# A change to a kernel

A Trainium2 kernel in raw Bass. Each change is traced through the code before it is run; then its result is given, and at the end why.

## The inputs

From the reference program:

~~~python
kernel_name = 'mk_seq_postln_d2_jaxref_r8_0f54eb'
~~~

The reference program's inputs, by name, type and shape:

~~~text
L0_attn_x: float32 [1, 2048, 128]
L0_attn_W_dkv: float32 [128, 32]
L0_attn_W_uk: float32 [32, 512]
L0_attn_W_uv: float32 [32, 512]
L0_attn_W_dq: float32 [128, 64]
L0_attn_W_uq: float32 [64, 512]
L0_attn_W_qr: float32 [64, 256]
L0_attn_W_kr: float32 [128, 32]
L0_attn_W_out: float32 [512, 128]
L0_attn_idx_wq: float32 [128, 256]
L0_attn_idx_wk: float32 [128, 64]
L0_attn_idx_w: float32 [4]
L0_attn_raw_delta: float32 [16]
L0_ffn_w_router: float32 [128, 32]
L0_ffn_w_gate: float32 [32, 128, 128]
L0_ffn_w_up: float32 [32, 128, 128]
L0_ffn_w_down: float32 [32, 128, 128]
L1_attn_gate_W: float32 [1152, 128]
L1_attn_value_W: float32 [128, 128]
L1_attn_gamma: float32 [128]
L1_attn_beta: float32 [128]
L1_ffn_Wg: float32 [8, 128]
L1_ffn_W1: float32 [8, 128, 88]
L1_ffn_W3: float32 [8, 128, 88]
L1_ffn_W2: float32 [8, 88, 128]
L1_ffn_Ws1: float32 [128, 176]
L1_ffn_Ws3: float32 [128, 176]
L1_ffn_Ws2: float32 [176, 128]
~~~

## The kernel

This version passes the check below. Parts that the changes do not touch are left out, as marked.

~~~python
from contextlib import ExitStack
import numpy as np
import concourse.bass as bass
from concourse import mybir
F32 = mybir.dt.float32
BF16 = mybir.dt.bfloat16
F16 = mybir.dt.float16
U32 = mybir.dt.uint32
ALU = mybir.AluOpType
ACT = mybir.ActivationFunctionType
P = 128
L = 2048
D = 128
NT = L // P
CKV, CQ = 32, 64
NH, DH, DR = 8, 64, 32
# ... lines 17 to 22 left out
QB = 16
NB = P // QB
# ... lines 25 to 35 left out
NXB = 4
NEW = 5
ONE_HOT = (1, 2, 4)
KTM = max(ONE_HOT, default=0) + 1
KW = 3 * DR
GW = GPB * KW
RING_G, RING_X = 21, 3
RING = RING_G + RING_X
NVS, NOH = 7, 6
# ... lines 45 to 49 left out
ROLL = 32
E1, H1 = 8, 88
HID = (E1 + 2) * H1
NHB = -(-HID // P)
HLAST = HID - P * (NHB - 1)
BLOCKS = (NHB - 1,) + tuple(range(NHB - 1))
WR = 32
CH = 512
NCH = L // CH
TPC = CH // P
LN_EPS = 1e-5
SUM_EPS = 1e-20
def keys_of(t):
    return P if t == 0 else P * t + LW
def chunks_of(t):
    return -(-keys_of(t) // CH)
def ring_order(n):
    return sum(1 for m in range(n) if m // NB not in ONE_HOT)
def hot_order(n):
    return sum(1 for m in range(n) if m // NB in ONE_HOT)
def hot_tiles(n):
# ... lines 71 to 77 stand in the diff
def index_plan():
    items = [("sum", 1, c) for c in range(chunks_of(1))]
    for t in range(1, NT):
        nxt = chunks_of(t + 1) if t + 1 < NT else 0
        at = [TOP_STEPS if t == 1 else (c + 1) * TOP_STEPS // (nxt + 1) for c in range(nxt)]
        for k in range(TOP_STEPS):
            items.append(("top", t, k))
            items += [("sum", t + 1, c) for c in range(nxt) if at[c] == k + 1]
    def cost(item):
        kind, t, i = item
        if kind == "sum":
            return 3 * 1.16 * min(CH, keys_of(t) - CH * i) / 1000 + 0.2
        return (1.04 * keys_of(t) / 1000 + 0.07) if i < TOP_STEPS - 1 else 0.1
    other = (0.0, 0.9, 1.9, 1.3, 0.0, 0.6, 0.0, 0.8)
    def hot(n):
        return 0.25 * (n // NB + 1) + 0.2 if n // NB in ONE_HOT else 0.0
    def lay(level):
        plan, done_at, top_end, n, left = {}, {0: N0}, {0: N0}, N0 + 2, 0.0
        for item in items:
            m = chunk_base(item[1]) + item[2]
            first = N0
            if item[0] == "sum":
                first = done_at[m - 1] + 2 if n >= -6 else done_at[m - 2] + 2 if m >= 2 else N0
# ... lines 101 to 120 left out
    for t in range(2, NT):
        for c in range(chunks_of(t)):
            m = chunk_base(t) + c
            last = done_at[m] - 2
            first = max(last - 1, done_at[m - 2] if m >= 2 else N0, done_at[m - 1] - 2 if m >= 1 else N0)
# ... lines 126 to 147 left out
    row = np.arange(P)
# ... lines 149 to 178 left out
def program(nc, dram, out):
    with ExitStack() as ctx:
        def sb(name, shape, dt=F32):
            return ctx.enter_context(nc.sbuf_tensor(name, shape, dt))
        def sem(name):
            return ctx.enter_context(nc.semaphore(name))
# ... lines 185 to 200 left out
        xr = sb("xr", [P, NT, D])
# ... lines 202 to 210 left out
        w_vo = sb("w_vo", [CKV, NH, D])
# ... lines 212 to 222 left out
        at = 2 * NG * P - NT * (DR + CKV) - NT * P
# ... lines 224 to 233 left out
        QF = sb("QF", [P, NH, P])
# ... lines 235 to 238 left out
        KT = sb("KT", [P, 2, GPB, P])
        S = sb("S", [P, 2, NS])
        PR = sb("PR", [P, 4, 2 * P])
# ... lines 242 to 244 left out
        OT = ot_region[0:CKV, :].rearrange("p (a b q h) -> p a b q h", a=2, b=NB, q=QB)
# ... lines 246 to 248 left out
        xa = sb("xa", [P, D])
# ... lines 250 to 276 left out
                    for i in range(len(ONE_HOT))]
        w_value = kiT[:, 0:D]
        w_gates = kiT[:, D:D * (1 + NGATE)]
        EW = 3 * EG * D
        w_ex = [region[:, EW * i:EW * (i + 1)].rearrange("p (w e n) -> p w e n", w=3, e=EG)
                for region, i in ((qiT[:, :, :].rearrange("p a n -> p (a n)"), 0),
                                  (qiT[:, :, :].rearrange("p a n -> p (a n)"), 1),
                                  (R[:, :, :, :].rearrange("p a h n -> p (a h n)"), 0),
                                  (R[:, :, :, :].rearrange("p a h n -> p (a h n)"), 1),
                                  (tab[:, :, :, :].rearrange("p a t f -> p (a t f)"), 0))]
        w_up = xT[:, 0:2 * HID].rearrange("p (a n) -> p a n", a=2)
        w_down = cq_region[:, 0:NHB * D].rearrange("p (e n) -> p e n", e=NHB)
        gamma = cq_region[:, NHB * D:(NHB + 1) * D]
        beta = cq_region[:, (NHB + 1) * D:(NHB + 2) * D]
        w_g8 = cq_region[:, (NHB + 2) * D:(NHB + 2) * D + E1]
        at = (NHB + 2) * D + E1
        spread_f = cq_region[0:WR, at:at + (NHB - 1) * P // 2]
        ident_f = cq_region[:, at + (NHB - 1) * P // 2:at + (NHB - 1) * P // 2 + P // 2]
        psK = ctx.enter_context(nc.psum_tensor("psK", [P, CH], F32))
        psX = ctx.enter_context(nc.psum_tensor("psX", [P, CH], F32))
        psS = [ctx.enter_context(nc.psum_tensor(f"psS{i}", [P, CH], F32)) for i in range(2)]
        psP = ctx.enter_context(nc.psum_tensor("psP", [P, CH], F32))
# ... lines 299 to 304 stand in the diff
            k_t k_ev s_mm s_min p_exp p_t p_cp pv orec p_nrm o_cp v_ld
            y_mm bn ln_a x1_n x1d x1_t x1_cp lg_mm lg_e rt_a rt cum_mm lg_cp rte plc slots_ready ld_l1
            kb oh oh_mm vs_t vs_cp ix_w""".split()
        s = {n: sem("s_" + n) for n in names}
        s_we = [sem(f"s_we{i}") for i in range(NEW)]
        s_sct = [sem(f"s_sct{i}") for i in range(4)]
        s_g = [sem(f"s_g{i}") for i in range(RING)]
        s_ib = [sem(f"s_ib{i}") for i in range(2)]
        index_pairs, index_steps = index_plan()
        def load_experts(sp, k):
            for i, w in enumerate(("w_gate", "w_up", "w_down")):
                sp.dma_start(w_ex[k % NEW][:, i, :, :],
                             dram[w][EG * k:EG * (k + 1)].rearrange("e h f -> h e f")).then_inc(s_we[k % NEW], 16)
        def rotary_angles(eng, link, tmp, tables):
            cd = dlt[:, 6:7, 0:HALF].to_broadcast([P, NT, HALF])
            sd = dlt[:, 7:8, 0:HALF].to_broadcast([P, NT, HALF])
            for k in tables:
                c, sn = tab[:, 2 * k, :, :], tab[:, 2 * k + 1, :, :]
                for dst, a, b, op in ((2 * k, c, sn, ALU.subtract), (2 * k + 1, sn, c, ALU.add)):
                    link(eng.tensor_tensor(tmp[:, 0, :, :], a, cd, ALU.mult))
                    link(eng.tensor_tensor(tmp[:, 1, :, :], b, sd, ALU.mult))
                    link(eng.tensor_tensor(rot[:, dst, :, :], tmp[:, 0, :, :], tmp[:, 1, :, :], op))
        def proj_banks(c):
            return [psI[0], psI[1], psK, psX] if c == 0 else [psS[1], psP, psK, psX]
# ... lines 329 to 341 left out
        for region, view, parts in (
# ... lines 343 to 347 left out
                ("OT", ot_region[:, :], (("sl", 2 * CH), ("hd", 2 * CH))),
                ("OT, before", ot_region[:, :], (("hid", 2 * EG * C0), ("sil", 2 * EG * C0))),
# ... lines 350 to 359 left out
        second_sync, second_gpsimd, second_tensor, second_scalar, second_vector = second_part(nc, dram, out, ctx, sem, strips, dict(
            cst=cst, ident=ident, xr=xr, gm=gm, slot_out=slot_out, w_ex=w_ex, s_we=s_we, load_experts=load_experts,
# ... lines 362 to 364 left out
            again=again, banks=[psK, psX, psI[0], psI[1], psS[0], psP, psS[1], psM]))
        with nc.Block() as block:
            @block.sync
            def _(sp):
# ... lines 369 to 386 left out
                sp.dma_start(xr[:, :, :], dram["x"]).then_inc(s["ld_late"], 16)
# ... lines 388 to 495 left out
            def _(pe):
# ... lines 497 to 526 left out
                for h in range(2):
                    for i in range(8):
                        t = 8 * h + i
                        mm = pe.matmul([psS[0], psM][h][:, 64 * i:64 * i + 64], xT[:, P * t:P * (t + 1)], w_kv[:, :],
                                       start=True, stop=True, skip_group_check=True)
                    mm.then_inc(s["kv_mm"], 1)
# ... lines 533 to 539 left out
                for h in range(NH):
                    mm = pe.matmul(psP[0:CQ, CKV * h:CKV * (h + 1)], w_uqT[:, h, :], w_ukT[:, h, :],
                                   start=True, stop=True, skip_group_check=True)
                mm.then_inc(s["w_mm"], 1)
                for j in range(2):
                    pe.wait_ge(s["w_cp"], 1 + j)
                    for h in range(4):
                        mm = pe.matmul(psP[0:CKV, D * h:D * (h + 1)], w_uvT[:, 4 * j + h, :], w_out[:, 4 * j + h, :],
                                       start=True, stop=True, skip_group_check=True)
                    mm.then_inc(s["w_mm"], 1)
                def q_project(t):
# ... lines 551 to 555 left out
                    if t >= 1:
                        pe.wait_ge(s["q_cp"], 2 * t)
                    pe.matmul(psM[:, :], cqT[:, P * t:P * (t + 1)], w_q[:, :], start=True,
                              stop=True).then_inc(s["q_mm"], 1)
                def q_transpose(t, j):
# ... lines 561 to 563 left out
                    else:
                        pe.wait_ge(s["q_cp"], 2 * t + 1)
                    for h in range(4):
                        mm = pe.transpose(psM[:, P * h:P * (h + 1)], QF[:, 4 * j + h, :], ident)
                    mm.then_inc(s["q_t"], 1)
                def front(n):
# ... lines 570 to 573 left out
                    if n >= 1:
                        pe.wait_ge(s["k_ev"], n)
# ... lines 576 to 579 left out
                    for j in range(GPB):
                        mm = pe.transpose(psK[0:KW, P * j:P * (j + 1)], ring[ring_order(n) % RING][:, j, :], ident)
                    mm.then_inc(s["k_t"], 1)
                def front_one_hot(n):
                    t = n // NB
                    pe.wait_ge(s["k_ev"], n)
                    pe.wait_ge(s["kb"], 7)
                    for kt in range(t + 1):
                        o = hot_tiles(n) + kt
                        pe.wait_ge(s["oh"], o + 1)
                        for part in range(3):
                            mm = pe.matmul(psK[0:KW, :], key_part[part][:, kt, :], one_hot[o % NOH],
                                           start=(kt == 0 and part == 0), stop=(kt == t and part == 2),
                                           skip_group_check=True)
                        mm.then_inc(s["oh_mm"], 1)
                def values_transpose(n):
                    for j in range(GPB):
                        mm = pe.transpose(psS[n % 2][:, 2 * P + CKV * j:2 * P + CKV * (j + 1)], KT[2 * DR:3 * DR, n % 2, j, :],
                                          ident[2 * DR:3 * DR, 2 * DR:3 * DR])
                    mm.then_inc(s["vs_t"], 1)
                def rank_transpose():
                    pe.wait_ge(s["rope"], 12)
                    pe.transpose(PX[0:2 * DR, 0:NSEL], rank_tab[0:NSEL, :, :, :].rearrange("p a k f -> p (a k f)"),
# ... lines 603 to 614 stand in the diff
                    qb = Q[:, t % 2, QB * b:QB * (b + 1), :].rearrange("p q h -> p (q h)")
                    for j in range(GPB):
                        pe.matmul(ps[32 * j:32 * j + 32, 0:P], qb[0:KW, 32 * j:32 * j + 32], KT[0:KW, n % 2, j, :],
                                  start=True, stop=True, skip_group_check=True)
                    w0 = PAD if t == 0 and b < 4 else P * t + QB * b
                    pe.matmul(ps[:, P:NS], qb[2 * DR:, :], klocT[2 * DR:, w0:w0 + WIN],
                              start=True, stop=True, skip_group_check=True).then_inc(s["s_mm"], 1)
                def p_transpose(n):
                    if n >= 1:
                        pe.wait_ge(s["p_cp"], n)
                    if n >= 2:
                        pe.wait_ge(s["o_cp"], n - 1)
                    if n // NB not in ONE_HOT:
                        keep_warm(psP, WARM_P if n + LAG_T < NT * NB else WARM_T)
                    pe.wait_ge(s["p_nrm"], n + 1)
                    for i in range(2):
                        mm = pe.transpose(psP[:, P * i:P * (i + 1)], PR[:, n % 4, P * i:P * (i + 1)], ident)
                    mm.then_inc(s["p_t"], 1)
                def weighted(n):
                    t, b = divmod(n, NB)
                    pe.wait_ge(s["p_cp"], n + 1)
                    pe.wait_ge(s["v_ld"], 16 * (5 + t))
                    if n >= 1:
                        pe.wait_ge(s["o_cp"], n)
                    o = psP[0:CKV, 2 * P:3 * P]
                    pe.matmul(o, V[:, t % 2, b, :], PT[0:WIN, n % 2, P:2 * P], start=True, stop=False,
                              skip_group_check=True)
                    if t in ONE_HOT:
                        pe.wait_ge(s["vs_cp"], hot_order(n) + 1)
                    for j in range(GPB):
                        rows = vs[hot_order(n) % NVS][:, j, :] if t in ONE_HOT \
                            else ring[ring_order(n) % RING][:, j, 2 * DR:]
                        mm = pe.matmul(o[:, 32 * j:32 * j + 32], rows,
                                       PT[:, n % 2, 32 * j:32 * j + 32], start=False, stop=(j == GPB - 1),
                                       skip_group_check=True)
# ... lines 650 to 662 stand in the diff
                    pe.wait_ge(s["x1_cp"], t + 1)
                    pe.matmul(PX[:, 0:E0], x1T[:, :], w_router[:, :], start=True, stop=True,
                              skip_group_check=True).then_inc(s["lg_mm"], 1)
                def cumulate(t):
                    pe.wait_ge(s["rt"], 5 * t + 4)
                    pe.matmul(PX[:, E0:2 * E0], cst[:, C_TRI:C_TRI + P], onehot[:, :], start=True, stop=False,
                              skip_group_check=True)
                    pe.matmul(PX[:, E0:2 * E0], ones, ohsum[:, :], start=False, stop=True,
                              skip_group_check=True).then_inc(s["cum_mm"], 1)
                for n in range(N0, N1):
                    st, b = divmod(n, NB)
                    if n > NT * NB:
                        keep_warm(psK, 2 if n < NT * NB + NB else 3)
                    if 0 <= n - LAG_T < NT * NB:
                        p_transpose(n - LAG_T)
                    if 0 <= n - LAG_W < NT * NB:
                        weighted(n - LAG_W)
                    if n == 1:
                        rank_transpose()
                    if 0 <= n < NT * NB:
                        front(n)
                    if 0 <= n - LAG_S < NT * NB:
                        scores(n - LAG_S)
                    if n == -NB:
                        for i in range(NT // 4):
                            if i == 0:
                                pe.wait_ge(s["lrot"], 2)
                                pe.wait_ge(s["lat_row"], 4)
                                pe.wait_ge(s["zeroed"], 5)
                            if i >= 2:
                                pe.wait_ge(s["lT_cp"], i - 1)
                            for j in range(4):
                                pe.transpose([psK, psP][i % 2][:, P * j:P * (j + 1)], lrow[:, 4 * i + j, :],
                                             ident).then_inc(s["lT"], 1)
                    for t, u in index_pairs.get(n, ()):
                        index_pair(t, u)
                    if 0 <= st + 1 < NT:
                        if b == 4:
                            q_transpose(st + 1, 0)
                        if b == 5:
# ... lines 703 to 717 stand in the diff
                def relu_pair(t, u):
                    c, pair = u // 2, u % 2
                    w = min(CH, keys_of(t) - CH * c)
                    m = 2 * chunk_base(t) + u
                    if m // 2 >= 2:
                        act.wait_ge(s["comb"], 3 * (m // 2 - 1))
                    for i in range(2):
                        act.wait_ge(s["i_mm"], 2 * m + i + 1)
                        act.activation(R[:, (m // 2) % 2, 2 * pair + i, 0:w], psI[i][:, 0:w],
                                       ACT.Relu).then_inc(s["i_relu"], 1)
                    if pair == 0:
                        if c == 0 and t >= 2:
                            act.wait_ge(s["topk"], TOP_STEPS * (t - 1))
                        act.wait_ge(s["i_relu"], 2 * m + 1)
                        act.activation(SC[:, t % 2, CH * c:CH * c + w], R[:, (m // 2) % 2, 0, 0:w], ACT.Copy,
                                       scale=w_i[:, 0:1]).then_inc(s["i_first"], 1)
                act.wait_ge(s["ld_raw"], 16)
                act.activation(dlt[:, 0, :], raw[:, :], ACT.Exp, scale=-1.0).then_inc(s["rope_a"], 1)
                act.wait_ge(s["rope"], 3)
                act.activation(dlt[:, 3, :], dlt[:, 2, :], ACT.Sin).then_inc(s["rope_a"], 1)
                act.activation(dlt[:, 4, :], dlt[:, 2, :], ACT.Sin, scale=0.5).then_inc(s["rope_a"], 1)
# ... lines 739 to 756 left out
                for dst, lat in ((grow, DR), (lrow, 2 * DR)):
                    for h in range(2):
                        src = [psS[0], psM][h][:, :].rearrange("p (t d) -> p t d", d=64)[:, :, DR:]
# ... lines 760 to 769 left out
                for j in range(2):
                    act.wait_ge(s["w_mm"], 2 + j)
                    act.activation(w_vo[:, 4 * j:4 * j + 4, :].rearrange("p h d -> p (h d)"), psP[0:CKV, :],
# ... lines 773 to 789 left out
                def q_evac(t, j):
# ... lines 791 to 793 left out
                    act.activation(Q[:, t % 2, :, 4 * j:4 * j + 4].rearrange("p q h -> p h q"),
                                   psM[:, :].rearrange("p (h q) -> p h q", h=4), ACT.Copy).then_inc(s["q_cp"], 1)
# ... lines 796 to 807 left out
                def k_copy(n):
# ... lines 809 to 813 left out
                    act.activation(KT[0:KW, n % 2, :, :].rearrange("p g i -> p (g i)"), psK[0:KW, :],
                                   ACT.Copy).then_inc(s["k_ev"], 1)
                def values_copy(n):
# ... lines 817 to 823 left out
                    act.activation(vs[m % NVS].rearrange("p j n -> p (j n)"), psS[n % 2][:, 2 * P:3 * P], ACT.Copy
                                   ).then_inc(s["vs_cp"], 1)
                def rank_copy():
# ... lines 827 to 829 left out
                    act.activation(rank_t[0:2 * DR, :], PX[0:2 * DR, 0:NSEL], ACT.Copy).then_inc(s["w_cp"], 1)
# ... lines 831 to 835 left out
                def o_copy(n):
                    t, b = divmod(n, NB)
                    act.wait_ge(s["pv"], n + 1)
                    if b == 0 and t >= 2:
                        act.wait_ge(s["y_mm"], t - 1)
                    act.activation(OT[:, t % 2, b, :, :].rearrange("p q h -> p (q h)"), psP[0:CKV, 2 * P:3 * P],
                                   ACT.Copy).then_inc(s["o_cp"], 1)
                def norm_scale(t):
                    act.wait_ge(s["bn"], 3 * t + 3)
# ... lines 845 to 848 left out
                def x1_copy(t):
                    act.wait_ge(s["x1_n"], t + 1)
                    act.activation(xr[:, t, :], x1[:, t % 4, :], ACT.Copy, scale=2.0).then_inc(s["x1d"], 1)
                    act.wait_ge(s["x1_t"], t + 1)
                    act.activation(x1T[:, :], PX, ACT.Copy).then_inc(s["x1_cp"], 1)
                def gate_exp(t):
                    act.wait_ge(s["rt"], 5 * t + 1)
                    act.activation(rex[:, :], rlog[:, :], ACT.Exp, bias=rsm[:, 0:1],
                                   accum_out=rsm[:, 1:2]).then_inc(s["lg_e"], 1)
                for n in range(N0, N1):
                    st, b = divmod(n, NB)
                    if 0 <= n - LAG_N < NT * NB:
                        p_norm(n - LAG_N)
                    if 0 <= n - LAG_E < NT * NB:
                        exps(n - LAG_E)
                        if (n - LAG_E) // NB in ONE_HOT:
                            values_copy(n - LAG_E)
                    if 0 <= n - LAG_T < NT * NB:
                        p_copy(n - LAG_T)
                    if 0 <= n - LAG_W < NT * NB:
                        o_copy(n - LAG_W)
                    if n == 2:
                        rank_copy()
                    for t, u in index_pairs.get(n - 1, ()):
                        relu_pair(t, u)
                    if 0 <= n < NT * NB:
                        k_copy(n)
                    if n == -NB:
                        for i in range(NT // 4):
                            act.wait_ge(s["lT"], 4 * i + 4)
                            act.activation(klocT[2 * DR:, PAD + CH * i:PAD + CH * (i + 1)], [psK, psP][i % 2][2 * DR:, :],
                                           ACT.Copy).then_inc(s["lT_cp"], 1)
                    if 0 <= st + 1 < NT:
                        if b == 1:
                            q_softplus(st + 1)
                        if b == 3:
                            q_copies(st + 1)
                        if b == 5:
                            q_evac(st + 1, 0)
                        if b == 6:
                            q_evac(st + 1, 1)
# ... lines 890 to 899 stand in the diff
                def combine(t, c):
                    w = min(CH, keys_of(t) - CH * c)
                    m = chunk_base(t) + c
                    dst = SC[:, t % 2, CH * c:CH * c + w]
                    dve.wait_ge(s["i_first"], m + 1)
                    dve.wait_ge(s["i_relu"], 4 * (m + 1))
                    for h in range(1, NIH):
                        if h > 1:
                            dve.wait_ge(s["comb"], 3 * m + h - 1)
                        dve.scalar_tensor_tensor(out=dst, in0=R[:, m % 2, h, 0:w], scalar=w_i[:, h:h + 1], in1=dst,
                                                 op0=ALU.mult, op1=ALU.add).then_inc(s["comb"], 1)
                def index_mask(t):
                    dve.wait_ge(s["comb"], 3 * chunk_base(t + 1))
                    lo = keys_of(t) - P
                    m = C_IM0 if t == 0 else C_IM
                    dst = SC[:, t % 2, lo:lo + P]
                    dve.tensor_tensor(dst, dst, cst[:, m:m + P], ALU.add).then_inc(s["im"], 1)
                def topk_step(t, k):
                    r, what = divmod(k, 3)
                    a = SC[:, t % 2, 0:keys_of(t)]
                    if k == 0:
# ... lines 921 to 946 left out
                link(dve.tensor_scalar(dlt[:, 0, :], dlt[:, 0, :], 1.0, None, ALU.add))
                link(dve.reciprocal(dlt[:, 1, :], dlt[:, 0, :]))
                link(dve.tensor_scalar(dlt[:, 2, :], dlt[:, 1, :], float(-2 * np.pi), float(np.pi),
                                       ALU.mult, ALU.add))
                dve.wait_ge(s["rope_a"], 3)
                link(dve.tensor_tensor(dlt[:, 5, :], dlt[:, 4, :], dlt[:, 4, :], ALU.mult))
                link(dve.tensor_scalar(dlt[:, 6, :], dlt[:, 5, :], 2.0, -1.0, ALU.mult, ALU.add))
                link(dve.tensor_scalar(dlt[:, 7, :], dlt[:, 3, :], -1.0, None, ALU.mult))
                for h in range(2):
                    dve.wait_ge(s["kv_mm"], h + 1)
                    kr = [psS[0], psM][h][:, :].rearrange("p (t d) -> p t d", d=64)[:, :, 0:DR]
                    dve.tensor_scalar(kmu[:, 8 * h:8 * h + 8, :], kr, 30.0, None, ALU.min).then_inc(s["mu"], 1)
                for h in range(2):
# ... lines 960 to 962 left out
                    kr = [psS[0], psM][h][:, :].rearrange("p (t d) -> p t d", d=64)[:, :, 0:DR]
# ... lines 964 to 976 left out
                for k, (a, b, op) in enumerate(((cr, sr, ALU.subtract), (sr, cr, ALU.add))):
# ... lines 978 to 986 left out
                for i, (a, b, op) in enumerate(((m1, m2, ALU.subtract), (m2, m1, ALU.add))):
# ... lines 988 to 998 left out
                def q_rotate(t, part):
# ... lines 1000 to 1020 left out
                    dve.tensor_tensor(QF[:, :, o + HALF:o + DR], ts[:, :, 0, :], tc[:, :, 1, :],
                                      ALU.add).then_inc(s["q_chain"], 1)
# ... lines 1023 to 1042 left out
                def key_rank(n):
# ... lines 1044 to 1049 left out
                    dve.tensor_tensor(to, src, rank_t[0:KW, None, :].to_broadcast([KW, QB, NSEL]),
                                      ALU.mult).then_inc(s["k_ev"], 1)
# ... lines 1052 to 1059 left out
                    dve.tensor_tensor(key_rest, src, hi, ALU.subtract).then_inc(s["kb"], 1)
                    dve.wait_ge(s["kb"], 3)
                    dve.tensor_copy(mid, key_rest).then_inc(s["kb"], 1)
                    dve.wait_ge(s["kb"], 4)
                    dve.tensor_tensor(key_rest, key_rest, mid, ALU.subtract).then_inc(s["kb"], 1)
                    dve.wait_ge(s["kb"], 5)
                    dve.tensor_copy(lo, key_rest).then_inc(s["kb"], 1)
                    dve.wait_ge(s["kb"], 6)
                    for v in key_part:
                        ins = dve.tensor_copy(v[:, :, 0:DR], v[:, :, DR:2 * DR])
                    ins.then_inc(s["kb"], 1)
                def s_minimum(n):
                    t, b = divmod(n, NB)
                    dve.wait_ge(s["s_mm"], n + 1)
                    if n >= 2:
                        dve.wait_ge(s["p_exp"], n - 1)
                    m = C_MASK0 if t == 0 and b < 4 else C_MASK
                    dve.tensor_tensor_reduce(out=S[:, n % 2, :], in0=psS[n % 2][:, 0:NS], in1=cst[:, m:m + NS],
                                             scale=1.0, scalar=3.0e38, op0=ALU.add, op1=ALU.min,
                                             accum_out=nmin[:, n % 2:n % 2 + 1]).then_inc(s["s_min"], 1)
                def row_inverse(n):
                    dve.wait_ge(s["p_exp"], n + 1)
# ... lines 1082 to 1090 stand in the diff
                    dve.bn_aggr(out=mv[:, 0, :], in_=stats[:, 0, :]).then_inc(s["bn"], 1)
                def normalize(t):
                    dve.wait_ge(s["ln_a"], 2 * t + 2)
                    if t >= 4:
                        dve.wait_ge(s_sct[t % 4], 16 * (t // 4))
                        dve.wait_ge(s["x1d"], t - 3)
                        dve.wait_ge(s["x1_cp"], t - 3)
                    dve.tensor_scalar(x1[:, t % 4, :], xa[:, :], mv[:, 0, 0:1], lnv[:, 1, 0:1], ALU.subtract,
                                      ALU.mult).then_inc(s["x1_n"], 1)
                def route(t):
                    dve.wait_ge(s["lg_mm"], t + 1)
                    if t >= 1:
                        dve.wait_ge(s["lg_e"], t)
                    dve.tensor_copy(rlog[:, :], PX[:, 0:E0]).then_inc(s["lg_cp"], 1)
                    dve.wait_ge(s["lg_cp"], t + 1)
                    dve.max(out=r8[:, :], in_=rlog[:, :]).then_inc(s["rt_a"], 1)
                    dve.wait_ge(s["rt_a"], 4 * t + 1)
                    dve.tensor_scalar(rsm[:, 0:1], r8[:, 0:1], -1.0, None, ALU.mult).then_inc(s["rt"], 1)
                    dve.max_index(out=r8i[:, :], in_max=r8[:, :], in_values=rlog[:, :]).then_inc(s["rt"], 1)
                    dve.wait_ge(s["rt"], 5 * t + 2)
                    dve.tensor_copy(rsm[:, 2:3], r8i[:, 0:1]).then_inc(s["rt"], 1)
                    dve.wait_ge(s["rt"], 5 * t + 3)
                    dve.tensor_scalar(onehot[:, :], cst[:, C_IOTA:C_IOTA + E0], rsm[:, 2:3], None,
                                      ALU.is_equal).then_inc(s["rt"], 1)
                def place(t):
                    dve.wait_ge(s["cum_mm"], t + 1)
                    dve.tensor_tensor(ohsum[:, :], ohsum[:, :], onehot[:, :], ALU.add).then_inc(s["rt"], 1)
                    dve.tensor_tensor_reduce(out=rjunk[:, :], in0=PX[:, E0:2 * E0], in1=onehot[:, :], scale=1.0,
                                             scalar=0.0, op0=ALU.mult, op1=ALU.add,
                                             accum_out=rsm[:, 3:4]).then_inc(s["rte"], 1)
                    dve.wait_ge(s["rte"], t + 1)
                    dve.wait_ge(s["lg_e"], t + 1)
                    dve.tensor_scalar(rsm[:, 4:5], rsm[:, 3:4], float(C0), None, ALU.is_le).then_inc(s["rt_a"], 1)
                    dve.reciprocal(rsm[:, 5:6], rsm[:, 1:2]).then_inc(s["rt_a"], 1)
                    dve.scalar_tensor_tensor(out=rsm[:, 6:7], in0=rsm[:, 2:3], scalar=float(C0), in1=rsm[:, 3:4],
                                             op0=ALU.mult, op1=ALU.add).then_inc(s["rt_a"], 1)
                    dve.wait_ge(s["rt_a"], 4 * t + 4)
                    dve.tensor_tensor(gm[:, t:t + 1], rsm[:, 5:6], rsm[:, 4:5], ALU.mult).then_inc(s["plc"], 1)
                    dve.tensor_scalar(rsm[:, 7:8], rsm[:, 4:5], -2.0 * NSLOT, 2.0 * NSLOT - 1.0, ALU.mult,
                                      ALU.add).then_inc(s["plc"], 1)
                    dve.tensor_scalar(slot_out[:, t:t + 1], rsm[:, 6:7], -1.0, float(NSLOT - 1), ALU.add,
                                      ALU.min).then_inc(s["plc"], 1)
                    dve.wait_ge(s["plc"], 3 * (t + 1))
                    dve.tensor_tensor(slot_in[:, t:t + 1], rsm[:, 6:7], rsm[:, 7:8],
                                      ALU.add).then_inc(s["slots_ready"], 1)
                for n in range(N0, N1):
                    st, b = divmod(n, NB)
                    if 0 <= n + 1 < NT * NB:
# ... lines 1139 to 1144 stand in the diff
                        split_keys()
                    if 0 <= n < NT * NB and n // NB in ONE_HOT:
                        key_rank(n)
                    if 0 <= st + 1 < NT:
                        if b == 1:
                            q_min(st + 1)
                        if b == 2:
                            q_rotate(st + 1, 0)
# ... lines 1153 to 1160 stand in the diff
                            if i == chunks_of(t) - 1:
# ... lines 1162 to 1174 stand in the diff
    w_value, w_gates, w_up, w_down = k["w_value"], k["w_gates"], k["w_up"], k["w_down"]
    gamma, beta, w_g8 = k["gamma"], k["beta"], k["w_g8"]
    spread, ident16 = k["spread"], k["ident16"]
    bank = k["banks"]
    GC = EG * C0
    xb = m["xb"].rearrange("p (a e n) -> p a e n", a=NXB, e=EG)
    yb = m["yb"].rearrange("p (a e n) -> p a e n", a=2, e=EG)
    xbT = m["xbT"].rearrange("p (a n) -> p a n", a=2)
    hid = m["hid"].rearrange("p (a n) -> p a n", a=2)
    sil = m["sil"].rearrange("p (a n) -> p a n", a=2)
    yg = m["yg"].rearrange("p (t n) -> p t n", t=NT)
    x2 = m["x2"].rearrange("p (t n) -> p t n", t=NT)
    x2T, vT = m["x2T"], m["vT"]
    sig = m["sig"].rearrange("p (a n) -> p a n", a=4)
    acc, tmp = m["acc"], (m["tmp"], m["tmp2"])
    x3 = m["x3"].rearrange("p (a t n) -> p a t n", a=2, t=TPC)
    x3T = m["x3T"].rearrange("p (a n) -> p a n", a=2)
    sl = m["sl"].rearrange("p (a n) -> p a n", a=2)
    hd = [m["hd"][:, 0:CH], m["hd"][:, CH:2 * CH], m["hd2"]]
    wT = m["wT"][0:WR, :].bitcast(BF16)
    n1 = m["n1"].rearrange("p (t n) -> p t n", t=TPC)
    s2 = m["s2"].rearrange("p (t n) -> p t n", t=TPC)
    accf = m["accf"].rearrange("p (t n) -> p t n", t=TPC)
    res = m["res"].rearrange("p (t n) -> p t n", t=TPC)
    def sb(name, shape, dt=F32):
        return ctx.enter_context(nc.sbuf_tensor(name, shape, dt))
# ... lines 1201 to 1215 left out
    names = """xbt xbt_cp gate up silu hid y_mm y_cp z ln pool_r x2_n x2_t x2_cp v_mm v_cp wrap
# ... lines 1217 to 1229 left out
    def second_sync(sp):
# ... lines 1231 to 1242 left out
        for g in range(NXB, NEG):
            load_slots(g)
            if g < NEG - 1:
                sp.wait_ge(s["y_mm"], g - NXB + 1)
# ... lines 1247 to 1251 left out
    def second_gpsimd(pool):
# ... lines 1253 to 1263 left out
        def root(n_stats):
            pool.wait_ge(s["ln"], n_stats)
            pool.tensor_scalar(rstd[:, :], mv[:, :, 1], LN_EPS, None, ALU.add).then_inc(s["pool_r"], 1)
# ... lines 1267 to 1272 left out
        for c in range(NCH):
            pool.tensor_tensor(x2[:, TPC * c:TPC * (c + 1), :], x2[:, TPC * c:TPC * (c + 1), :],
                               beta[:, None, :].to_broadcast([P, TPC, D]), ALU.add).then_inc(s["x2b"], 1)
        seen = 8 * NCH
        for j in range(-1, NCH + 1):
# ... lines 1278 to 1280 left out
            if j + 1 < NCH:
# ... lines 1282 to 1289 left out
                pool.tensor_tensor(s2, n1, x2[:, TPC * c:TPC * (c + 1), :], ALU.add).then_inc(s["lnp"], 1)
                seen += 8
                root(seen)
    def second_tensor(pe):
# ... lines 1294 to 1300 left out
        def expert_transpose(g):
# ... lines 1302 to 1304 left out
            for e in range(EG):
                mm = pe.transpose(bank[g % 2][:, C0 * e:C0 * (e + 1)], xb[0:C0, g % NXB, e, :],
                                  ident[0:C0, 0:C0])
            mm.then_inc(s["xbt"], 1)
        def expert_up(g):
# ... lines 1310 to 1313 left out
            for e in range(EG):
                mm = pe.matmul(expert_gate[g % 2][:, C0 * e:C0 * (e + 1)], w_ex[g % NEW][:, 0, e, :],
                               xbT[:, g % 2, C0 * e:C0 * (e + 1)], start=True, stop=True, skip_group_check=True)
            mm.then_inc(s["gate"], 1)
            if g >= 2:
                pe.wait_ge(s["hid"], g - 1)
            for e in range(EG):
                mm = pe.matmul(expert_linear[g % 2][:, C0 * e:C0 * (e + 1)], w_ex[g % NEW][:, 1, e, :],
                               xbT[:, g % 2, C0 * e:C0 * (e + 1)], start=True, stop=True, skip_group_check=True)
            mm.then_inc(s["up"], 1)
        def expert_down(g):
# ... lines 1325 to 1327 left out
            for e in range(EG):
                mm = pe.matmul(bank[4 + g % 2][0:C0, D * e:D * (e + 1)], hid[:, g % 2, C0 * e:C0 * (e + 1)],
                               w_ex[g % NEW][:, 2, e, :], start=True, stop=True, skip_group_check=True)
            mm.then_inc(s["y_mm"], 1)
# ... lines 1332 to 1340 left out
        for c in range(NCH):
# ... lines 1342 to 1345 left out
            for t in range(TPC):
                mm = pe.transpose(bank[c % 2][:, P * t:P * (t + 1)], x2[:, TPC * c + t, :], ident)
            mm.then_inc(s["x2_t"], 1)
# ... lines 1349 to 1368 left out
        def mixed_transpose(c):
# ... lines 1370 to 1373 left out
            for t in range(TPC):
                mm = pe.transpose(bank[0][:, P * t:P * (t + 1)], acc[:, P * t:P * (t + 1)], ident)
            mm.then_inc(s["o_t"], 1)
        def x3_transpose(c):
# ... lines 1378 to 1380 left out
            for t in range(TPC):
                mm = pe.transpose(bank[0][:, P * t:P * (t + 1)], x3[:, c % 2, t, :], ident)
            mm.then_inc(s["x3_t"], 1)
        def route_logits(c):
            pe.wait_ge(s["x3_cp"], c + 1)
            for t in range(TPC):
                mm = pe.matmul(bank[1][:, E1 * t:E1 * (t + 1)], x3T[:, c % 2, P * t:P * (t + 1)], w_g8,
                               start=True, stop=True, skip_group_check=True)
            mm.then_inc(s["lg_mm"], 1)
# ... lines 1390 to 1401 left out
        def weights_transpose(c):
# ... lines 1403 to 1407 left out
            for t in range(TPC):
                mm = pe.matmul(bank[1][0:WR, P * t:P * (t + 1)], wsplit[:, t, :], ident16,
                               start=True, stop=True, skip_group_check=True)
            mm.then_inc(s["wt_mm"], 1)
# ... lines 1412 to 1418 left out
        def ffn_down(c, i):
# ... lines 1420 to 1427 left out
            for t in range(TPC):
                mm = pe.matmul(bank[6][:, D * t:D * (t + 1)], hd[n % 3][0:rows, P * t:P * (t + 1)],
                               w_down[0:rows, BLOCKS[i], :], start=(i == 0 and t == 0), stop=(i == NHB - 1),
                               skip_group_check=True)
            mm.then_inc(s["d_mm"], 1)
# ... lines 1433 to 1453 left out
    def second_scalar(act):
# ... lines 1455 to 1459 left out
        def expert_store(g):
            act.wait_ge(s["y_mm"], g + 1)
# ... lines 1462 to 1519 left out
    def second_vector(dve):
# ... lines 1521 to 1526 left out
        for g in range(NEG):
# ... lines 1528 to 1531 left out
            if g >= 2:
                dve.wait_ge(s["y_mm"], g - 1)
            dve.tensor_tensor(hid[:, g % 2, :], sil[:, g % 2, :], (bank[3], bank[7])[g % 2][:, 0:GC],
                              ALU.mult).then_inc(s["hid"], 1)
        for c in range(NCH):
            dve.wait_ge(s_yg[c], at_yg[c] + 16 * TPC)
            for i in range(TPC):
                t = TPC * c + i
                dve.scalar_tensor_tensor(out=yg[:, t, :], in0=yg[:, t, :], scalar=gm[:, t:t + 1],
                                         in1=xr[:, t, :], op0=ALU.mult, op1=ALU.add).then_inc(s["z"], 1)
# ... lines 1542 to 1583 left out
        def mix(c, g):
# ... lines 1585 to 1588 left out
            dve.tensor_tensor(acc, acc, tmp[g % 2], ALU.add).then_inc(s["acc_done"], 1)
# ... lines 1590 to 1618 left out
        def route_top(c):
            b = 14 * c
            dve.wait_ge(s["lexp"], c + 1)
            dve.tensor_reduce(lsum[:, :], lg[:, :, :], mybir.AxisListType.X, ALU.add).then_inc(s["rt"], 1)
# ... lines 1623 to 1637 left out
        def route_weights(c):
            b = 14 * c
            dve.tensor_tensor(den[:, 0, :], t8[:, :, 0], t8[:, :, 1], ALU.add).then_inc(s["rt"], 1)
            dve.wait_ge(s["rt"], b + 9)
            dve.tensor_scalar(den[:, 0, :], den[:, 0, :], SUM_EPS, None, ALU.add).then_inc(s["rt"], 1)
# ... lines 1643 to 1653 left out
            dve.tensor_tensor(oh[:, 0, :, :], oh[:, 0, :, :], oh[:, 1, :, :], ALU.add).then_inc(s["wts"], 1)
# ... lines 1655 to 1687 left out
        def accumulate(c):
# ... lines 1689 to 1692 left out
            dve.tensor_tensor(accf, src, x3[:, c % 2, :, :], ALU.add).then_inc(s["dacc"], 1)
# ... lines 1694 to 1806 left out
~~~

## The check

Each version is built for the chip and then run in the instruction-level simulator with its race detector on. The run must end, and the outputs must be finite and agree with the reference within bounds. A version can fail by a data race, a semaphore race, a deadlock, NaN or inf, wrong values, a read of memory that it has not written, or a refusal by the build. The simulator fills memory that was never written with NaN and refuses most reads of bytes that still belong to an earlier tile.

## Change 1, to the kernel above

~~~diff
--- before.py
+++ after.py
@@ -71,7 +71,7 @@
     return sum(m // NB + 1 for m in range(n) if m // NB in ONE_HOT)
 def chunk_base(t):
     return sum(chunks_of(u) for u in range(t))
-N0, N1 = -2 * NB, NT * NB + 2 * NB
+N0, N1 = -2 * NB, NT * NB + 2 * NB + 3
 INDEX_END = NB * (NT - 2) - -1
 START_ROOM = 1.1
 TOP_STEPS = 12
@@ -299,6 +299,7 @@
         psI = [ctx.enter_context(nc.psum_tensor(f"psI{i}", [P, CH], F32)) for i in range(2)]
         psM = ctx.enter_context(nc.psum_tensor("psM", [P, CH], F32))
         PX = psX[:, 0:P]
+        PY = psS[1][:, 3 * P:4 * P]
         names = """ld_cst ld_tab ld_x ld_x2 ld_w ld_raw ld_late zeroed zslots kv_mm
             w_mm w_cp kproj kproj_cp rope_p lat_row key_l mu lrot kr_out val_out g_rot lT lT_cp rope rope_a
             i_mm i_relu i_first comb im topk idx_ready q_mm q_e q_chain qf_a q_t q_cp
@@ -603,12 +604,17 @@
                                  ident[0:NSEL, 0:NSEL]).then_inc(s["w_mm"], 1)
                 def scores(n):
                     t, b = divmod(n, NB)
-                    pe.wait_ge(s["k_ev"], n + 1)
-                    pe.wait_ge(s["q_cp"], 2 * t + 2)
                     if n >= 2:
                         pe.wait_ge(s["s_min"], n - 1)
                     if n >= 2 and (n - 2) // NB in ONE_HOT:
                         pe.wait_ge(s["vs_cp"], hot_order(n - 2) + 1)
+                    if b == 1 and t >= 2:
+                        pe.wait_ge(s["bn"], 3 * (t - 2) + 1)
+                    if b == NB - 1 and t >= 1:
+                        out_project(t - 1)
+                        pe.wait_ge(s["y_mm"], t)
+                    pe.wait_ge(s["k_ev"], n + 1)
+                    pe.wait_ge(s["q_cp"], 2 * t + 2)
                     if t in ONE_HOT:
                         values_transpose(n)
                     ps = psS[n % 2]
@@ -650,13 +656,15 @@
                     mm.then_inc(s["pv"], 1)
                 def out_project(t):
                     pe.wait_ge(s["o_cp"], NB * (t + 1))
-                    if t >= 1:
-                        pe.wait_ge(s["rte"], t)
+                    if t == NT - 1:
+                        pe.wait_ge(s["bn"], 3 * t)
                     for h in range(NH):
-                        mm = pe.matmul(PX, OT[:, t % 2, :, :, h].rearrange("p b q -> p (b q)"), w_vo[:, h, :],
+                        mm = pe.matmul(PY, OT[:, t % 2, :, :, h].rearrange("p b q -> p (b q)"), w_vo[:, h, :],
                                        start=(h == 0), stop=(h == NH - 1), skip_group_check=True)
                     mm.then_inc(s["y_mm"], 1)
                 def x1_transpose(t):
+                    if t >= 1:
+                        pe.wait_ge(s["rte"], t)
                     pe.wait_ge(s["x1_n"], t + 1)
                     pe.transpose(PX, x1[:, t % 4, :], ident).then_inc(s["x1_t"], 1)
                 def router(t):
@@ -703,15 +711,15 @@
                             q_transpose(st + 1, 1)
                     if 0 <= st + 2 < NT and b == 7:
                         q_project(st + 2)
+                    if n == NB * (NT + 1):
+                        out_project(NT - 1)
                     if 0 <= st - 2 < NT:
-                        if b == 0:
-                            out_project(st - 2)
-                        if b == 3:
+                        if b == 5:
                             x1_transpose(st - 2)
-                        if b == 5:
+                        if b == 7:
                             router(st - 2)
-                        if b == 7:
-                            cumulate(st - 2)
+                    if 0 <= st - 3 < NT and b == 1:
+                        cumulate(st - 3)
                 second_tensor(pe)
             @block.scalar
             def _(act):
@@ -890,10 +898,10 @@
                     if 0 <= st - 2 < NT:
                         if b == 2:
                             norm_scale(st - 2)
-                        if b == 4:
+                        if b == 6:
                             x1_copy(st - 2)
-                        if b == 6:
-                            gate_exp(st - 2)
+                    if 0 <= st - 3 < NT and b == 1:
+                        gate_exp(st - 3)
                 second_scalar(act)
             @block.vector
             def _(dve):
@@ -1082,9 +1090,10 @@
                     if n >= 2:
                         dve.wait_ge(s["p_nrm"], n - 1)
                     dve.reciprocal(rinv[:, n % 2:n % 2 + 1], psumr[:, n % 4:n % 4 + 1]).then_inc(s["orec"], 1)
-                def add_and_stats(t):
+                def add_inputs(t):
                     dve.wait_ge(s["y_mm"], t + 1)
-                    dve.tensor_tensor(xa[:, :], PX, xr[:, t, :], ALU.add).then_inc(s["bn"], 1)
+                    dve.tensor_tensor(xa[:, :], PY, xr[:, t, :], ALU.add).then_inc(s["bn"], 1)
+                def row_stats(t):
                     dve.wait_ge(s["bn"], 3 * t + 1)
                     dve.bn_stats(out=stats[:, 0, :], in_=xa[:, :]).then_inc(s["bn"], 1)
                     dve.wait_ge(s["bn"], 3 * t + 2)
@@ -1139,6 +1148,8 @@
                         g_rotate(n + 1)
                     if 0 <= n - LAG_M < NT * NB:
                         s_minimum(n - LAG_M)
+                    if b == 1 and 0 <= st - 2 < NT:
+                        add_inputs(st - 2)
                     if 0 <= n - LAG_R < NT * NB:
                         row_inverse(n - LAG_R)
                     if n == 1:
@@ -1153,8 +1164,10 @@
                         if b == 3:
                             q_rotate(st + 1, 1)
                     if 0 <= st - 2 < NT:
-                        if b == 6:
-                            route(st - 2)
+                        if b == 3:
+                            normalize(st - 2)
+                    if 0 <= st - 3 < NT and b == 0:
+                        route(st - 3)
                     for kind, t, i in index_steps.get(n, ()):
                         if kind == "sum":
                             combine(t, i)
@@ -1162,13 +1175,10 @@
                                 index_mask(t)
                         else:
                             topk_step(t, i)
-                    if 0 <= st - 2 < NT:
-                        if b == 1:
-                            add_and_stats(st - 2)
-                        if b == 2:
-                            normalize(st - 2)
-                        if b == 7:
-                            place(st - 2)
+                    if 0 <= st - 2 < NT and b == 1:
+                        row_stats(st - 2)
+                    if 0 <= st - 3 < NT and b == 2:
+                        place(st - 3)
                 second_vector(dve)
 def second_part(nc, dram, out, ctx, sem, m, k):
     cst, ident, xr, gm, w_ex, s_we = k["cst"], k["ident"], k["xr"], k["gm"], k["w_ex"], k["s_we"]
~~~

### Trace

1. Hunks, in order.
   - `N1` grows by 3.
   - `PY = psS[1][:, 3 * P:4 * P]` is a new name.
   - `scores` gets reordered waits, a `bn` wait at b=1, and at b=7 `out_project(t - 1)` plus a `y_mm` wait.
   - `out_project` writes PY instead of PX. Its `rte` wait moves to `x1_transpose`, and a `bn` wait is added for tile 15.
   - PE calls move: x1_transpose to b=5, router to b=7 and cumulate to the next tile's b=1; the last out_project stays at n=136.
   - ACT: x1_copy moves to b=6, gate_exp to the next tile's b=1.
   - DVE: `add_and_stats` is split. `add_inputs` follows s_minimum at b=1, `row_stats` stays at b=1's end, normalize moves to b=3, route to st-3 b=0, place to st-3 b=2.

2. Are bytes of PY shared? psS[1] holds scores in columns 0:NS, and values in 256:384 (`2 * P + CKV * j`, j<4). `PR` is `[P, 4, 2 * P]` and NS feeds two 128-column transposes, so scores end by 256. PY is 384:512, within the 512-column bank. PY's bytes are disjoint from the scores and values; the bank is not.

3. PE writing PY against earlier readers of psS[1]. For t=1, b=7, n=15 is odd. The call comes after `pe.wait_ge(s["s_min"], n - 1)`, value 14, so s_minimum(13) has finished. Tile 1 is hot, so `vs_cp` covers values_copy(13). For t=5, n=47: s_min>=46 covers 45, and values are not in use. The previous PY reader, add_inputs(t-2), was awaited at b=1 by `bn >= 3 * (t - 2) + 1`: t=2 waits 1, t=15 waits 40. All three classes of reader are closed before the first matmul.

4. Does `start` in the accumulation group hurt anything? The eight h matmuls are consecutive, only h=0 has start. The scores that follow all use start=True and do not accumulate. The Trainium skill's PSUM page says `first_mm` clears bits, not data, so PY keeps its sums while scores(n) writes the same bank.

5. DVE reading PY while PE writes scores(8t+7) into psS[1]: PE proceeds right after `pe.wait_ge(s["y_mm"], t)`, and add_inputs(t-1) is released by the same y_mm. What separates them? add_inputs(t-1) runs in DVE step 8t+9, after `s_minimum(n - LAG_M)`, that is s_minimum(8t+9-LAG_M), which waits `s_mm >= n + 1`. With LAG_M of 1 or 2 it covers scores(8t+7) on PE, so the read follows the write. With 3 or more it would collide. The LAG constants are left out. The new placement directly after s_minimum, ahead of row_inverse, fits a LAG_M of at most 2. The next odd scores, 8t+9, waits bn. So this closes only under that value.

6. ACT against DVE on the bank: for hot tiles 1, 2 and 4, values_copy(8t+7) reads psS[1] 256:384 after exps(8t+7), and no printed line orders it against add_inputs(t-1) reading 384:512. Both are reads of disjoint bytes. No data depends on the order, yet the PSUM page counts a ScalarE read with a VectorE read of one bank × quadrant as a collision on silicon. Whether the detector counts read pairs is not given. This stays an open risk.

7. Deadlock from scores(8T+1) waiting for add_inputs(T-2). DVE reaches step 8T+1 needing s_minimum(8T+1-LAG_M), so scores up to 8T when LAG_M>=1: available. Among its other needs are g_rotate(8T+2), on gathers outside the hot tiles, and route(T-3) at step 8T on router(T-3) in PE step 8T-1. PE stands at 8T+1+LAG_S, past both. No cycle.

8. Deadlock from out_project(t-1) inside scores(8t+7): it waits `o_cp >= 8t`. weighted(8t-1) is in PE step 8t-1+LAG_W, called before scores in its step, and PE stands at 8t+7+LAG_S. It suffices that LAG_W <= 8+LAG_S. The old code needed LAG_W <= 9 for out_project(t) at step 8t+16, so LAG_S>=1 keeps it. ACT's `o_copy(8t)` wait on y_mm>=t-1 needs out_project(t-2), in scores(8t-1): earlier.

9. Last tile: n=136 runs out_project(15), waiting o_cp>=128 and bn>=45. The o_cp value implies s_minimum(127) was consumed. bn=45 means tile 14's add and stats completed, at DVE step 129. add_inputs(15) is at step 137, when no scores remain.

10. PX chain with the moved wait. x1_transpose(t) waits `rte >= t`, hence place(t-1) has read PX. x1_copy reads; router waits x1_cp; route copies logits; cumulate waits rt>=5t+4; place reads and raises rte. For t=0 no rte wait is needed: rank_copy is at n=2 and x1_transpose(0) at n=21, behind many ACT handshakes. x1T is reused only after router(t-1), implied by rte.

11. Order of steps for t: normalize 8t+19, x1_transpose 8t+21, x1_copy 8t+22, router 8t+23, route 8t+24, cumulate and gate_exp 8t+25, place 8t+26. Then x1_transpose(t+1) is at 8t+29, after place(t). For t=15, place is at 146, and N1 = 128+16+3 = 147, so 146 is run.

12. Counts: bn still gets three per tile, rt 4+1, rt_a 1+3. gate_exp(t+1) overwriting rsm[:,1] waits rt 5t+6, which route raises only after `rt_a >= 4(t+1)+1`, thus after place's reciprocal. Route(t) overwrites onehot after place(t-1)'s cum_mm wait. mv is rewritten by row_stats(t) after normalize(t-1) waited for ln_a.

13. xa: normalize(t-1) at 8t+11 reads before add_inputs(t) at 8t+17 on the same queue, and normalize's x1_n passes through x1_transpose, router and route before then (`lg_mm` at 8t+16). That orders it. The xr overwrite in x1_copy(t) waits x1_n.

14. GpSimd scatters wait for slots_ready, now three DVE steps later. Their lines are left out. Normalize's `s_sct` wait, four tiles back, has ample distance: place(t-4) at 8t-6 against 8t+19.

15. Second part: psX and psS[1] become banks 1 and 6. Expert input depends on scattered slots, hence on place(15), so earlier reads are over.

16. Weighing: values are computed from the same operands, and the new waits resolve without a cycle. The riskiest access is add_inputs reading PY beside scores(8t+7), closed by the preceding s_minimum's s_mm wait if LAG_M is 1 or 2. A bank conflict is the leading alternative, followed by a hidden scatter-order deadlock. The forecast is a pass.

Verdict before the run: it passes the check (chance of passing: 69 in 100).

### Result

The version passed the check. It also gave the right result on a Trainium2 chip.

## Why change 1 passed

A near version failed with a data race:

~~~text
PsumBankConflict: PSUM bank conflict (core 0): PE WRITE(psS1) and the earlier PE WRITE(psS1) both use PSUM bank 3, partitions 0-31, and nothing orders them: the earlier instruction is PE instruction #441 and engine PE is only synchronized with PE instructions through #405. PSUM collision: two Tensor Engine matmuls from different row tiles (stationary operands at SBUF partitions 0 and 64, tiling mode 32x128) write the same PSUM bank quadrant (partitions 0-127 and 0-127) without ordering. The PE array runs different row tiles of one tiling mode concurrently; on trn2 this is NRT error 1004 (PSUM_COLLISION) at 4 or more fp32 columns per matmul and silently wrong sums at 1-2 columns.
[cut]
~~~

From that version to this one (the hunks that bear on the fault; 7 others are left out):

~~~diff
--- before.py
+++ after.py
@@ -613,4 +613,5 @@
                     if b == NB - 1 and t >= 1:
                         out_project(t - 1)
+                        pe.wait_ge(s["y_mm"], t)
                     pe.wait_ge(s["k_ev"], n + 1)
                     pe.wait_ge(s["q_cp"], 2 * t + 2)
~~~

The place most likely to break is inside `scores` at `b == NB - 1`. `out_project(t - 1)` writes `PY` in `psS[1]`, and the same call then writes scores into `psS[1]`, since n is odd there. `out_project` contracts over `CKV` = 32 rows from partition 0. `values_transpose`, which runs first on the hot tiles, uses `KT[2 * DR:3 * DR, ...]`, 32 rows from partition 64. The window product's `qb[2 * DR:, ...]` also starts at partition 64, but `Q` is filled from all 128 partitions of `psM`, so it has 64 rows. These are different row tiles writing 128 partitions of one bank; disjoint columns do not help. The skill's PSUM page says different row tiles may not access one bank at the same time, and that software must synchronise them.

The added `pe.wait_ge(s["y_mm"], t)` does this: the last matmul of the t-th `out_project` raises `y_mm` to t. The near version lacks that line. Its message names two PE writes to `psS1`, row tiles 0 and 64, mode 32x128, with nothing ordering them. The message does not name the calls; of the printed writers of `psS[1]`, 32 rows at partitions 0 and 64 fit `out_project` and the following `values_transpose`. The opposite order, older scores before `out_project`, is held by the wait on `s_min` at n - 1, whose reader follows the scores of n - 2.

The trace in hindsight. The forecast was right, but the trace did not close the real risk. Step 5 quotes the deciding wait, "`pe.wait_ge(s["y_mm"], t)`", only as the point that releases PE; step 4 treats the two PE writers only through `first_mm`. The row-tile hazard appears in no step.

Step 16 is false in "The riskiest access is add_inputs reading PY": the near run raced between two PE writes. The recounted step numbers and semaphore values hold. Steps 5, 7 and 8 rest on unprinted LAG constants, and step 5 guesses LAG_M; step 14 rests on unprinted scatter lines. The pass settles those doubts for this check. Step 6's ACT and DVE reads, which no printed line orders, stand in the passing version; the check raised nothing, and the reported chip run gave right values, which does not prove that the reads can never meet.

To carry over. When a PE result is moved into a bank that other PE work writes, compare the stationary operands' start partitions and row counts. Different row tiles of one tiling mode in one bank and quadrant need a completion wait or an explicit drain between them, even on the same engine and at disjoint columns.
